# A change to a kernel

A Trainium2 kernel in raw Bass. Each change is traced through the code before it is run; then its result is given, and at the end why.

## The inputs

The reference program's inputs, by name, type and shape:

~~~text
x: float32 [16, 64, 512]
ctx_4096: float32 [16, 64, 512]
pos_BxS2: int32 [16, 64]
mask_BxSxS2_ik0: int32 [16, 64, 64]
L0_xattn_Wq: float32 [64, 64]
L0_xattn_bq: float32 [64]
L0_xattn_Wk: float32 [64, 64]
L0_xattn_bk: float32 [64]
L0_xattn_Wv: float32 [64, 64]
L0_xattn_bv: float32 [64]
L0_xattn_Wo: float32 [64, 64]
L0_xattn_bo: float32 [64]
L0_ffn_gate_w: float32 [512, 8]
L0_ffn_expert_w: float32 [8, 512, 512]
L1_ffn_gate_w: float32 [512, 8]
L1_ffn_up_w: float32 [512, 1024]
L1_ffn_down_w: float32 [1024, 512]
L1_ffn_fc1_w: float32 [512, 256]
L1_ffn_fc2_w: float32 [256, 512]
L1_ffn_expert_w: float32 [256, 256]
L1_ffn_ln_gamma: float32 [512]
L1_ffn_ln_beta: float32 [512]
L2_xattn_Wq: float32 [512, 4096]
L2_xattn_Wk: float32 [512, 1024]
L2_xattn_Wv: float32 [512, 1024]
L2_xattn_Wo: float32 [4096, 512]
L2_ffn_weight: float32 [512, 512]
L2_ffn_bias: float32 [512]
L2_ffn_centroids: float32 [64, 512]
L2_ffn_assignments: int32 [512]
L3_xattn_Wq: float32 [512, 512]
L3_xattn_bq: float32 [512]
L3_xattn_Wk: float32 [512, 512]
L3_xattn_bk: float32 [512]
L3_xattn_Wv: float32 [512, 512]
L3_xattn_bv: float32 [512]
L3_xattn_interference: float32 [16, 4, 4]
L3_xattn_amp: float32 [1]
L3_xattn_Wo: float32 [512, 512]
L3_xattn_bo: float32 [512]
L3_ffn_c1_w: float32 [16, 512]
L3_ffn_c2_w: float32 [1792, 16]
L3_ffn_w1: float32 [1792, 512]
L3_ffn_w2t: float32 [1792, 512]
~~~

## The kernel

This version passes the check below. Parts that the changes do not touch are left out, as marked.

~~~python
from contextlib import ExitStack
import numpy as np
import concourse.bass as bass
from concourse import mybir
F32 = mybir.dt.float32
F32R = mybir.dt.float32r
I32 = mybir.dt.int32
U32 = mybir.dt.uint32
ALU = mybir.AluOpType
ACT = mybir.ActivationFunctionType
AX = mybir.AxisListType.X
P = 128
B, S, D = 16, 64, 512
NT = B * S // P
# ... lines 15 to 35 left out
def constants():
    k = np.arange(P)
    parts = {
        "ident": np.eye(P),
# ... lines 40 to 63 left out
def lay_out(i):
# ... lines 65 to 73 left out
    a = {"x": chunked(x), "c": chunked(c), "ct": chunked(c.T), "const": constants()[0]}
# ... lines 75 to 108 left out
X, XT, CT, C, CONST = 0, 4096, 8192, 12288, 16384
CONST_AT = constants()[1]
NCONST = (max(b for _, b in CONST_AT.values()) + 7) // 8 * 8
SMALL = CONST + NCONST
# ... lines 113 to 125 left out
class Machine:
    def __init__(self, nc, ctx, dram, out):
        self.nc, self.ctx, self.dram, self.out = nc, ctx, dram, out
        self.at = (nc.sbuf_base + 31) // 32 * 32
        self.A = self.buf("arena", 0, R)
        self.plain, self.split, self.words = None, None, 0
        self.bank = ctx.enter_context(nc.psum_tensor("banks", [P, 8, 512], F32))
        self.spare, self.fresh = [], 156
        self.vector_self, self.vector_own = self.sem("vector_self"), 0
        self.half_set, self.var_done, self.rstd_done, self.xn_done = (
            self.sem(n) for n in ("half_set", "var_done", "rstd_done", "xn_done"))
        self.turned, self.xt_done = self.sem("turned"), self.sem("xt_done")
    def sem(self, name, total=None):
        if self.fresh:
            self.fresh -= 1
            s = Sem(self.ctx.enter_context(self.nc.semaphore(name)), 0, total)
        else:
            old = self.spare.pop(0)
            s = Sem(old.sem, old.base + old.total, total)
        if total:
            self.spare.append(s)
        return s
    def buf(self, name, at, words, dtype=F32):
        assert at + words <= WORDS and at % 8 == 0
        return self.nc.alloc_sbuf_tensor_at(name, [P, words], dtype, offset=self.at + 4 * at)
    def use(self, name, words, split=0):
        self.words = words
        self.plain = self.buf(name, R, words)
        self.split = self.buf(name + "_split", R + words, split, F32R) if split else None
    def f(self, at, n, *shape):
        if at < R:
            t = self.A[:, at:at + n]
        elif at < R + self.words:
            t = self.plain[:, at - R:at - R + n]
        else:
            return self.r(at, n, *shape).bitcast(F32)
        return shaped(t, shape)
    def r(self, at, n, *shape):
        at -= R + self.words
        assert at >= 0
        return shaped(self.split[:, at:at + n], shape)
    def const(self, name):
        lo, hi = CONST_AT[name]
        return self.A[:, CONST + lo:CONST + hi]
    def load(self, sp, to, src, sem, part=P):
        sp.dma_start(self.f(to, src.shape[-1])[0:part, :], src).then_inc(sem.sem, 16)
    def own(self, v, ins):
        ins.then_inc(self.vector_self.sem, 1)
        self.vector_own += 1
        v.wait_ge(*self.vector_self(self.vector_own))
    def moments(self, v, norm, t):
        f = self.f
        self.own(v, v.bn_stats(f(STAT + 6 * t, 6), f(X + t * D, D)))
        ins = v.bn_aggr(f(MEAN + 2 * t, 2), f(STAT + 6 * t, 6))
        if t % 4 == 3:
            self.own(v, ins)
            var = f(MEAN + 2 * (t - 3), 8, 4, 2)[:, :, 1]
            v.tensor_scalar(f(RSTD + t - 3, 4), var, EPS, None, ALU.add).then_inc(self.var_done.sem, 1)
    def rsqrt(self, g, norm):
        if norm == 0:
            g.wait_ge(*self.half_set(1))
        for h in range(2):
            self.rsqrt_half(g, norm, h)
    def rsqrt_half(self, g, norm, h):
        f = self.f
        g.wait_ge(*self.var_done(2 * norm + h + 1))
        g.tensor_tensor(f(RSTD + 4 * h, 4), f(RSTD + 4 * h, 4), f(HALVES, 4), ALU.pow).then_inc(self.rstd_done.sem, 1)
    def scale(self, v, norm, xn):
        f = self.f
        for t in range(NT):
            if t % 4 == 0:
                v.wait_ge(*self.rstd_done(2 * norm + t // 4 + 1))
            v.tensor_scalar(f(xn + t * D, D), f(X + t * D, D), f(MEAN + 2 * t, 1), f(RSTD + t, 1), ALU.subtract,
                            ALU.mult).then_inc(self.xn_done.sem, 1)
def mm(pe, dst, lhsT, rhs, k=0, n=1):
    return pe.matmul(dst, lhsT=lhsT, rhs=rhs, start=(k == 0), stop=(k == n - 1))
def mm3(pe, dst, lhsT, rhs, k, n):
# ... lines 203 to 208 stand in the diff
    return s
def spread(t, count, step, n):
    return bass.AP(t.tensor, t.offset, [list(t.ap[0]), [step, count], [1, n]])
def attn0(m):
    f, A, bank, dram = m.f, m.A, m.bank, m.dram
    m.use("window", 2 * NT * KW + (1 + WIN) * D, 2 * WIN * D)
    K0, V0 = R, R + NT * KW
    TOP, PROD = V0 + NT * KW, CT
    DOTS = TOP + D
    ATT = DOTS + WIN * D
    AV, SLOTS, SUM = DOTS, 8, PROD + 2048
    seltr = m.buf("selt_split", CT, NT * P, F32R)
    w0_in, const_in = m.sem("w0_in", 16), m.sem("const_in", 16)
    x_in, c_in = [m.sem(f"x_in{h}", 16) for h in range(2)], [m.sem(f"c_in{h}", 16) for h in range(2)]
    pads_set, proj_mm, proj_out = (m.sem(n, k) for n, k in (("pads_set", 5), ("proj_mm", 24), ("proj_out", 24)))
    prod_v, prod_g, dots_mm, dots_out, max_done = (
        m.sem(n, k) for n, k in (("prod_v", 48), ("prod_g", 48), ("dots_mm", 128), ("dots_out", 16), ("max", 16)))
    sub_done, exp_done, sum_mm, sum_done, att_done, hi_done, low_done = (
        m.sem(n, 4) for n in ("sub", "exp0", "sum_mm", "sum_done", "att", "att_hi", "att_low"))
    selt_done, wide_mm, av_done, pair_done, out_mm = (
        m.sem(n, k) for n, k in (("selt_done", 1), ("wide_mm", 64), ("av_done", 64), ("pair_done", 32), ("out0_mm", 32)))
    add_done = m.sem("add0_done", NT)
    ON_V, ON_G = ((0, 2), (4, 6), (7,)), (1, 3, 5)
    Q_BANK = {0: 0, 2: 1, 4: 2, 6: 3, 7: 4}
    TURN = (0, 2, 1, 4, 6, 3, 7, 5)
    PAIRS = ((0, 2), (1, 3), (4, 6), (5, 7))
    todo = ([("k", t) for t in range(NT)] + [("v", t) for t in range(4)] + [("q", t) for t in range(NT)]
            + [("v", t) for t in range(4, NT)])
    place, ring = {}, 0
    for what, t in todo:
        if what == "k" and t < 5:
            place[what, t] = t
        elif what == "q" and t in Q_BANK:
            place[what, t] = Q_BANK[t]
        else:
            place[what, t], ring = 5 + ring % 3, ring + 1
    cuts = [slice(c * P, (c + 1) * P) for c in range(4)]
    scale0 = HD0 ** -0.5
    bias0 = f(W0 + 4 * P, 4)
    dots = f(DOTS, WIN * D, WIN, D)
    hi, lo = m.r(ATT, WIN * D, WIN, D), m.r(ATT + WIN * D, WIN * D, WIN, D)
    def over_w(at, cut):
        return f(at, D)[:, cut].unsqueeze(1).broadcast_to([P, WIN, P])
    def sync(sp):
        m.load(sp, W0, dram["w0"], w0_in)
        for h in range(2):
            m.load(sp, C + h * 2048, dram["c"][:, h * 2048:(h + 1) * 2048], c_in[h])
        for h in range(2):
            m.load(sp, X + h * 2048, dram["x"][:, h * 2048:(h + 1) * 2048], x_in[h])
        m.load(sp, CONST, dram["const"], const_in)
    def tensor(pe):
        pe.wait_ge(*w0_in(16))
        for n, (what, t) in enumerate(todo):
            b = place[what, t]
            earlier = [i for i in range(n) if place[todo[i]] == b]
            if earlier:
                pe.wait_ge(*proj_out(earlier[-1] + 1))
            if what == "q":
                pe.wait_ge(*m.xn_done(t + 1))
            else:
                pe.wait_ge(*c_in[t // 4](16))
            mm(pe, bank[:, b, :], f(W0 + "qkv".index(what) * P, P),
               f((XT if what == "q" else C) + t * D, D)).then_inc(proj_mm.sem, 1)
        pe.wait_ge(*const_in(16))
        pe.wait_ge(*proj_out(24))
        at = CONST + CONST_AT["selw"][0] + P - 16
        begun = set()
        for w in range(WIN):
            if w >= 3:
                pe.wait_ge(*max_done(w - 2))
            for t in TURN:
                if t in ON_G:
                    pe.wait_ge(*prod_g(w * 3 + ON_G.index(t) + 1))
                else:
                    pe.wait_ge(*prod_v(w * 3 + [t in ts for ts in ON_V].index(True) + 1))
                sel = A[:, at - 16 * (t % 2):at - 16 * (t % 2) + 32]
                second = (w, t // 2) in begun
                begun.add((w, t // 2))
                pe.matmul(bank[t // 2 * 32:t // 2 * 32 + 32, 5 + w % 3, :], lhsT=sel, rhs=f(PROD + t * D, D),
                          start=not second, stop=second).then_inc(dots_mm.sem, 1)
        for c, cut in enumerate(cuts):
            pe.wait_ge(*exp_done(c + 1))
# ... lines 291 to 296 stand in the diff
            p = k // 8
            pe.wait_ge(*pair_done(k + 1))
            if k % 8 == 0 and p >= 2:
                pe.wait_ge(*add_done(2 * (p - 1)))
            for i in range(2):
                s = mm(pe, bank[:, 4 + p % 2 * 2 + i, :], f(W0 + 3 * P, P), f(AV + (2 * k % SLOTS * 2 + i) * D, D),
                       k % 8, 8)
            s.then_inc(out_mm.sem, 1)
        for n in range(4 * WIN):
            p, w = n // WIN, n % WIN
            if n >= 2:
                pe.wait_ge(*av_done(n - 1))
            for x, part in enumerate((hi, lo)):
                for i, t in enumerate(PAIRS[p]):
                    rows = slice(t // 2 * 32, t // 2 * 32 + 32)
                    s = pe.matmul(bank[:, n % 2 * 2 + i, :], lhsT=seltr[rows, t * P:(t + 1) * P], rhs=part[rows, w, :],
                                  start=x == 0, stop=x == 1)
            s.then_inc(wide_mm.sem, 1)
            if n % 2 and n >= 5:
                to_out((n - 5) // 2)
        to_out(30)
        to_out(31)
    def vector(v):
        def scale(t):
            if t % 4 == 0:
                v.wait_ge(*m.rstd_done(t // 4 + 1))
            v.tensor_scalar(f(XT + t * D, D), f(X + t * D, D), f(MEAN + 2 * t, 1), f(RSTD + t, 1), ALU.subtract,
                            ALU.mult).then_inc(m.xn_done.sem, 1)
        def top(w):
            v.wait_ge(*dots_out(w + 1))
            if w:
                v.wait_ge(*max_done(w))
            else:
                v.wait_ge(*pads_set(5))
            v.tensor_tensor(f(TOP, D), bank[:, 5 + w % 3, :], f(TOP, D), ALU.max).then_inc(max_done.sem, 1)
        v.wait_ge(*x_in[0](16))
        for t in range(4):
            m.moments(v, 0, t)
        v.wait_ge(*x_in[1](16))
        m.moments(v, 0, 4)
        for t in range(4):
            scale(t)
        for t in range(5, NT):
            m.moments(v, 0, t)
        for t in range(4, NT):
            scale(t)
        v.wait_ge(*pads_set(4))
        for w in range(WIN):
            for i, ts in enumerate(ON_V):
                t, n = ts[0], len(ts)
                if w == 0:
                    v.wait_ge(*proj_out(todo.index(("q", ts[-1])) + 1))
                else:
                    v.wait_ge(*dots_mm(NT * (w - 1) + TURN.index(ts[-1]) + 1))
                step = ts[-1] - t
                v.tensor_tensor(spread(f(PROD + t * D, D), n, step * D, D), bank[:, Q_BANK[t]:Q_BANK[t] + n, :],
                                spread(f(K0 + t * KW + w, D), n, step * KW, D), ALU.mult).then_inc(prod_v.sem, 1)
                if i == 1 and w:
                    top(w - 1)
        top(WIN - 1)
        v.wait_ge(*max_done(WIN))
        for cut in cuts:
            v.tensor_tensor(dots[:, :, cut], dots[:, :, cut], over_w(TOP, cut), ALU.subtract).then_inc(sub_done.sem, 1)
        def divide(c):
            v.wait_ge(*sum_mm(c + 1))
            v.reciprocal(f(SUM, D)[:, cuts[c]], bank[:, c, 0:P]).then_inc(sum_done.sem, 1)
            v.wait_ge(*sum_done(c + 1))
            v.tensor_tensor(dots[:, :, cuts[c]], dots[:, :, cuts[c]], over_w(SUM, cuts[c]), ALU.mult).then_inc(att_done.sem, 1)
        def low(c):
            v.wait_ge(*hi_done(c + 1))
            v.tensor_tensor(lo[:, :, cuts[c]], dots[:, :, cuts[c]], hi[:, :, cuts[c]].bitcast(F32),
                            ALU.subtract).then_inc(low_done.sem, 1)
# ... lines 369 to 416 left out
    def scalar(act):
# ... lines 418 to 430 left out
        act.activation(seltr[:, :], f(CONST + CONST_AT["selt"][0], NT * P), ACT.Copy).then_inc(selt_done.sem, 1)
# ... lines 432 to 443 left out
def gate_turn(m, pe, rows_done, turned, to):
    pe.wait_ge(*rows_done(2))
    for t in range(NT):
        s = pe.transpose(m.bank[:, 7, t * E0:(t + 1) * E0], m.f(to + t * P, P)[0:E0, :], m.const("ident")[0:E0, 0:E0])
    s.then_inc(turned.sem, 1)
def ffn0(m):
    f, r, A, bank, dram = m.f, m.r, m.A, m.bank, m.dram
# ... lines 451 to 507 left out
    def vector(v):
# ... lines 509 to 533 left out
        for j, weight in ((0, TMP + 8), (1, TMP)):
            m.own(v, v.tensor_tensor(pick[j], m.const("iota8").unsqueeze(2).broadcast_to([P, E0, NT]),
# ... lines 536 to 582 left out
def attn1(m):
    f, A, bank, dram = m.f, m.A, m.bank, m.dram
# ... lines 585 to 611 left out
    def tensor(pe):
        pe.wait_ge(*start)
        pe.wait_ge(*lat_in(16))
        for j in range(NL):
            for k in range(NL):
                s = mm(pe, bank[:, 6 + j, :], f(EXT + k * LAT1 + j * P, P), f(FC2 + k * D, D), k, NL)
# ... lines 618 to 625 left out
        for t in range(NT):
            if t >= 2:
                pe.wait_ge(*kv_done(t - 1))
            for c in range(DC):
                s = mm(pe, bank[:, 2 + t % 2, 0:P], f(KET + c * N + t * P, P), f(CT + c * N + t * P, P), c, DC)
            s.then_inc(kv_mm.sem, 1)
        for t in range(NT):
            at = CONST + CONST_AT["selw"][0] + P - 16 - 16 * (t % 2)
            pe.wait_ge(*xe_done(t + 1))
            s = mm(pe, bank[t // 2 * 32:t // 2 * 32 + 32, 4, :], A[:, at:at + 32], f(XN + t * D, D), t % 2, 2)
        s.then_inc(sums_mm.sem, 1)
        pe.wait_ge(*rsum_done(1))
        def widen(t):
            at = CONST + CONST_AT["selt"][0] + t * P
            if t >= 2:
                pe.wait_ge(*q_done(t - 1))
            mm(pe, bank[:, t % 2, :], A[:, at:at + P], f(KE, D)).then_inc(wide_mm.sem, 1)
        def mix(c, k):
            if k == 0 and c >= 2:
                pe.wait_ge(*mix_out(c - 1))
            s = mm(pe, bank[:, 5 - c % 2, :], f(FC1T + k * D + c * P, P), f(PROD1 + k * D, D), k, NL)
# ... lines 647 to 651 left out
        for t in range(NT):
# ... lines 653 to 657 left out
            mm(pe, bank[:, 6 + t % 2, :], f(KV + t * P, P), f(XN + t * D, D)).then_inc(o_mm.sem, 1)
            mix(t // NL, t % NL)
    def vector(v):
# ... lines 661 to 668 left out
        for t in range(NT):
            v.wait_ge(*kv_mm(t + 1))
            v.scalar_tensor_tensor(f(KV + t * P, P), bank[:, 2 + t % 2, 0:P], f(KSUM + t, 1), m.const("block8"),
# ... lines 672 to 738 left out
def ffn1(m):
    f, bank, dram = m.f, m.bank, m.dram
# ... lines 741 to 752 left out
    lat_mm, lat_out, down_mm = (m.sem(f"ffn1_{n}", NT) for n in ("lat_mm", "lat", "down_mm"))
# ... lines 754 to 762 left out
    def tensor(pe):
# ... lines 764 to 784 left out
        def latent(t):
            if t >= 4:
                pe.wait_ge(*lat_out(t - 3))
# ... lines 788 to 819 left out
    def vector(v):
# ... lines 821 to 853 left out
        def total(t):
            y = y_of(t)
            v.wait_ge(*lat_out(t + 1))
# ... lines 857 to 881 left out
        for t in range(4, NT):
            total(t)
            if t > 4:
                normal(t - 1)
            if t > 5:
                final(t - 2)
        normal(NT - 1)
        final(NT - 2)
        final(NT - 1)
    def scalar(act):
        act.wait_ge(*start)
        for t in range(NT):
            act.wait_ge(*m.turned(8 + t + 1))
            act.activation(xs[0][:, :, t * P:(t + 1) * P], bank[:, t % 4, :].rearrange("p (c n) -> p c n", c=DC),
                           ACT.Copy).then_inc(m.xt_done.sem, 1)
        gate_rows(m, act, gate_mm, 0, rows_done, ROWS)
        def relu(n):
            act.wait_ge(*up_mm(n + 1))
            if n >= 2:
                act.wait_ge(*h_lo(n - 1))
            act.activation(f(SQ[n % 2], HALF), bank[:, n % 4, :], ACT.Relu).then_inc(relu_out.sem, 1)
        def h_high(n):
            act.wait_ge(*sq_out(n + 1))
            if n == 0:
                act.wait_ge(*gate_turned(1))
            act.activation(hs[0][:, n % NU1, :], f(SQ[n % 2], HALF), ACT.Copy).then_inc(h_hi.sem, 1)
        def latent(t):
            act.wait_ge(*lat_mm(t + 1))
            act.wait_ge(*rw_done(1))
            if t == 3:
                act.wait_ge(*beta_done(NT))
            act.activation(y_of(t), bank[:, 4 + t % 4, :], ACT.Copy, scale=f(RW + t, 1)).then_inc(lat_out.sem, 1)
        for h in range(2):
            for n in range(h * NU1, (h + 1) * NU1):
                relu(n)
                if n % NU1:
                    h_high(n - 1)
            h_high((h + 1) * NU1 - 1)
            for t in range(4 * h, 4 * h + 4):
                latent(t)
    def pool(g):
        def h_low(n):
            g.wait_ge(*h_hi(n + 1))
            g.tensor_tensor(hs[1][:, n % NU1, :], f(SQ[n % 2], HALF), hs[0][:, n % NU1, :].bitcast(F32),
                            ALU.subtract).then_inc(h_lo.sem, 1)
        def beta(t):
            x = f(X + t * D, D)
            g.tensor_tensor(x, x, f(BETA, D), ALU.add).then_inc(beta_done.sem, 1)
        def rstd(t):
            g.wait_ge(*ln_var(2 * t + 2))
            g.tensor_tensor(f(RSTD + t, 1), f(RSTD + t, 1), f(HALVES, 1), ALU.pow).then_inc(ln_rstd.sem, 1)
        def gamma(t):
            y = y_of(t)
            g.wait_ge(*ln_y(t + 1))
            g.tensor_tensor(y, y, f(LN1, D), ALU.mult).then_inc(ln_g.sem, 1)
        g.wait_ge(*ln1_in(32))
        for n in range(NU1):
            h_low(n)
            g.wait_ge(*m.xn_done(16 + n + 1))
            beta(n)
        for t in range(4):
            rstd(t)
            if t:
                gamma(t - 1)
        gamma(3)
        for n in range(NU1, 2 * NU1):
            h_low(n)
        m.rsqrt_half(g, 4, 0)
        for t in range(4, NT):
            rstd(t)
            if t > 4:
                gamma(t - 1)
        gamma(NT - 1)
        m.rsqrt_half(g, 4, 1)
    m.end = x_done(NT)
    return tensor, vector, scalar, pool, sync
def group_uses():
    uses = [("k", 0, h, 0) for h in range(2)] + [("q", 0, q, 0) for q in range(QH2)]
    for g in range(G2):
        nxt = g + 1 < G2
        uses += [("q", g, q, 1) for q in range(QH2)] + [("v", g, h, 0) for h in range(2)]
        uses += [("k", g + 1, 0, 0)] * nxt + [("a", g, 0, j) for j in range(4)]
        uses += [("q", g + 1, 0, 0)] * nxt + [("o", g, t, 0) for t in range(4)]
        uses += [("q", g + 1, 1, 0), ("q", g + 1, 2, 0)] * nxt + [("a", g, 1, j) for j in range(4)]
        uses += [("q", g + 1, 3, 0), ("k", g + 1, 1, 0)] * nxt + [("o", g, t, 1) for t in range(4)]
    return uses
def attn2(m):
    f, r, bank, dram, nc = m.f, m.r, m.bank, m.dram, m.nc
    STG_Q, STG_O, STG_KV = R, R + 2048, R + 4096
    QT, SC = XT, C + 2048
    PT, COS, SIN, MK, MNEG, VN = (R + 6144 + x for x in (0, 2048, 3072, 4096, 5120, 6144))
    KT = CONST + CONST_AT["selt"][0]
    POS, WRAP = PT, PT + 1024
    ROT, QC = C, C + 1024
    SPLIT = R + 13312
    m.use("grouped", 13312, 20480)
    XTS, WQS, WOS, ATS = SPLIT, SPLIT + 8192, SPLIT + 12288, SPLIT + 16384
    LQ, LA = DC * QH2 * D2, QH2 * HALF
    scale2 = D2 ** -0.5
    NB = 4
    uses = group_uses()
    at_use = {u: n for n, u in enumerate(uses)}
    turns = [u for u in uses if u[0] in "kq"]
    at_turn = {u: n for n, u in enumerate(turns)}
    by_vector = [u for u in uses if u[0] != "v"]
    at_vector = {u: n for n, u in enumerate(by_vector)}
    rope_in, pos_in, mask_in, q_in, kv_in, o_in = (m.sem(f"attn2_{n}_in") for n in ("rope", "pos", "mask", "q", "kv", "o"))
    xlo, pos_set, rope_mm, rope_out = (
        m.sem(f"attn2_{n}") for n in ("xlo", "onehot", "rope_mm", "rope_out"))
    use_mm, score_mm, turn_mm = m.sem("attn2_use_mm"), m.sem("attn2_score_mm"), m.sem("attn2_turn_mm")
    bank_v, bank_a = m.sem("attn2_bank_v"), m.sem("attn2_bank_a")
    rot_copied, rot_sin, rot_add = m.sem("attn2_rot"), m.sem("attn2_sin"), m.sem("attn2_rot_add")
    score_read, sub_done, exp_done, sum_done, att_done, turn_out = (
        m.sem(f"attn2_{n}") for n in ("score_read", "sub", "exp", "sum", "att", "turn_out"))
    at_hi, wq_hi, wq_lo, wq_lo0, wo_hi, wo_lo = (
        m.sem(f"attn2_{n}") for n in ("at_hi", "wq_hi", "wq_lo", "wq_lo0", "wo_hi", "wo_lo"))
    start = m.end
    xs = [r(XTS + x * DC * N, DC * N, DC, N) for x in (0, 1)]
    wqs = [r(WQS + x * LQ, LQ) for x in (0, 1)]
    wos = [r(WOS + x * LQ, LQ) for x in (0, 1)]
    ats = [r(ATS + x * LA, LA, QH2, HALF) for x in (0, 1)]
    def vector_has(e, u):
        e.wait_ge(*bank_v(at_vector[u] + 1))
    def group_load(sp, g, lo, hi, to, sem):
        sp.dma_start(f(to, hi - lo), dram["attn2"][g, :, lo:hi]).then_inc(sem.sem, 16)
    def sync(sp):
        sp.wait_ge(*start)
        m.load(sp, STG_KV, dram["rope"], rope_in)
        sp.dma_start(f(POS, N).bitcast(I32), dram["pos"]).then_inc(pos_in.sem, 16)
        sp.dma_start(f(MK, N).bitcast(I32), dram["mask"]).then_inc(mask_in.sem, 16)
        group_load(sp, 0, 0, 2048, STG_Q, q_in)
        sp.wait_ge(*rope_mm(4))
        group_load(sp, 0, 2048, 3072, STG_KV, kv_in)
        group_load(sp, 0, 3072, 5120, STG_O, o_in)
        sp.wait_ge(*wq_lo0(1))
        group_load(sp, 1, 0, 2048, STG_Q, q_in)
        for g in range(G2 - 1):
            sp.wait_ge(*use_mm(at_use["o", g - 1, 3, 1] + 1 if g else 6))
            group_load(sp, g + 1, 2048, 3072, STG_KV + (g + 1) % 2 * 1024, kv_in)
            sp.wait_ge(*wo_lo(g + 1))
            group_load(sp, g + 1, 3072, 5120, STG_O, o_in)
            if g + 2 < G2:
# ... lines 1024 to 1035 stand in the diff
            for h in range(2):
                for c in range(MAXPOS // P):
                    s = mm(pe, bank[:, 4 + 2 * j + h, :], f(STG_KV + c * 2 * D2 + j * D2, D2),
                           f(XT + c * N + h * HALF, HALF), c, MAXPOS // P)
                s.then_inc(rope_mm.sem, 1)
        pe.wait_ge(*rope_out(4))
        pe.wait_ge(*xlo(NT))
        def take(u):
            n = at_use[u]
            if n >= NB:
                old = uses[n - NB]
                if old[0] == "v":
                    pe.wait_ge(*bank_a(2 * old[1] + old[2] + 1))
                else:
                    vector_has(pe, old)
            return bank[:, n % NB, :]
        def k_rows(g, h):
            to = take(("k", g, h, 0))
            for c in range(DC):
                s = mm(pe, to, f(STG_KV + g % 2 * 1024 + c * D2, D2), f(CT + c * N + h * HALF, HALF), c, DC)
            s.then_inc(use_mm.sem, 1)
        def q_rows(g, q, h, between=None):
            to = take(("q", g, q, h))
            for c in range(DC):
                s = mm3(pe, to, [w[:, c * QH2 * D2 + q * D2:][:, 0:D2] for w in wqs],
                        [x[:, c, h * HALF:(h + 1) * HALF] for x in xs], c, DC)
                if c == DC - 1:
                    s.then_inc(use_mm.sem, 1)
                if between:
                    between(c)
        def v_rows(g, h):
            to = take(("v", g, h, 0))
            for t in range(4):
                for c in range(DC):
                    s = mm(pe, to[:, t * P:(t + 1) * P], f(CT + c * N + (4 * h + t) * P, P),
                           f(STG_KV + g % 2 * 1024 + DC * D2 + c * D2, D2), c, DC)
            s.then_inc(use_mm.sem, 1)
        def score(h, c):
            for bb, hp in [(bb, hp) for bb in range(8) for hp in range(2)][4 * c:4 * c + 4]:
                at = (bb // 2 * 4 + hp * 2 + bb % 2) * 64
                s = mm(pe, bank[:, 4 + at // 512, at % 512:at % 512 + 64],
                       f(QT + ((8 * h + bb) * QH2 + 2 * hp) * S, 2 * S), f(KT + (8 * h + bb) * S, S))
            if c == 3:
                s.then_inc(score_mm.sem, 1)
        def turn(g, h):
            for k in range(2):
                pe.wait_ge(*att_done(2 * g + h + 1))
                if 2 * g + h:
                    pe.wait_ge(*turn_out(2 * (2 * g + h - 1) + k + 1))
                for j in range(4):
                    s = pe.transpose(bank[:, 6 + k, j * P:(j + 1) * P], f(SC + h * 1024 + (4 * k + j) * P, P),
                                     m.const("ident"))
                s.then_inc(turn_mm.sem, 1)
        def apply(g, h):
            for k in range(2):
                pe.wait_ge(*bank_a(2 * g + h + 1))
                pe.wait_ge(*turn_out(2 * (2 * g + h) + k + 1))
                pair = [take(("a", g, h, 2 * k + b2)) for b2 in range(2)]
                for bp in (2 * k, 2 * k + 1):
                    for b2, to in enumerate(pair):
                        rows = slice(b2 * 64, b2 * 64 + 64)
                        s = mm(pe, to[:, (bp % 2) * 256:(bp % 2 + 1) * 256], f(VN + (4 * h + bp) * P, P)[rows, :],
                               f(PT + h * 1024 + bp * 256, 256)[rows, :])
                        if bp % 2:
                            s.then_inc(use_mm.sem, 1)
        def output(g, t, h):
            vector_has(pe, ("a", g, h, 1 if t < 2 else 3))
            to = take(("o", g, t, h))
            for q in range(QH2):
                s = mm3(pe, to, [x[:, q, t * P:(t + 1) * P] for x in ats], [w[:, q * D:(q + 1) * D] for w in wos], q, QH2)
            s.then_inc(use_mm.sem, 1)
        pe.wait_ge(*kv_in(16))
# ... lines 1108 to 1151 left out
    def vector(v):
# ... lines 1153 to 1167 left out
        for c in range(MAXPOS // P):
            v.tensor_scalar(f(XT + c * N, N), f(POS, N), m.const("posid")[:, c:c + 1], None,
# ... lines 1170 to 1308 left out
            if nxt:
                rotary(("k", g + 1, 0, 0))
            apply_high(g, 0)
            if nxt:
                rotary(("q", g + 1, 0, 0))
            exps(g, 1)
            if nxt:
                rotary(("q", g + 1, 1, 0))
            turn(g, 1)
            if nxt:
                rotary(("q", g + 1, 2, 0))
            act.wait_ge(*use_mm(at_use["o", g, 3, 0] + 1))
            apply_high(g, 1)
            if nxt:
                rotary(("q", g + 1, 3, 0))
                rotary(("k", g + 1, 1, 0))
    def pool(g_):
        def rotary(u):
            i, h = at_turn[u], u[2] if u[0] == "k" else u[3]
            rot = f(ROT + i % 2 * HALF, HALF)
            g_.wait_ge(*rot_copied(i + 1))
            g_.tensor_tensor(rot, rot, f(SIN + h * HALF, HALF), ALU.mult).then_inc(rot_sin.sem, 1)
        def divide(g, h):
            rows, tot = f(SC + h * 1024, 1024, 16, 64), f(SOFT + 32 * h + 16, 16)
            g_.wait_ge(*sum_done(2 * g + h + 1))
            g_.tensor_tensor(rows, rows, tot.unsqueeze(2).broadcast_to([P, 16, 64]), ALU.mult).then_inc(att_done.sem, 1)
        g_.wait_ge(*start)
        for u in uses[0:6]:
            rotary(u)
        for g in range(G2):
            nxt = g + 1 < G2
            rotary(("q", g, 0, 1))
            rotary(("q", g, 1, 1))
            divide(g, 0)
            rotary(("q", g, 2, 1))
            rotary(("q", g, 3, 1))
            if nxt:
                g_.wait_ge(*wq_hi(g + 2))
                g_.tensor_tensor(wqs[1], f(STG_Q, LQ), wqs[0].bitcast(F32), ALU.subtract).then_inc(wq_lo.sem, 1)
                rotary(("k", g + 1, 0, 0))
                rotary(("q", g + 1, 0, 0))
            divide(g, 1)
            if nxt:
                for q in range(1, QH2):
                    rotary(("q", g + 1, q, 0))
                rotary(("k", g + 1, 1, 0))
    m.end = bank_v(len(by_vector))
    return tensor, vector, scalar, pool, sync
W3, WO3, SM3 = R, R + 31744, R + 8192
C1S, C1H = W0, W0 + 384
def ffn2(m):
    f, bank, dram = m.f, m.bank, m.dram
    WT, CENT, XN = R + 12288, C + 2048, R + 19456
    DT, ASG, AHOT, RSEL, ONES, YD, QSEL = (R + 14336 + 512 * j for j in range(7))
    YS = (YD, QSEL + 256)
    m.use("dense", 33856)
    w_in, cent_in, asg_in = m.sem("ffn2_w_in"), m.sem("ffn2_cent_in"), m.sem("ffn2_assign_in")
    m.w3_in, m.wo3_in, m.sm3_in = m.sem("attn3_w_in"), m.sem("attn3_wo_in"), m.sem("attn3_small_in")
    ahot_done, dots_mm, sub_done, exp_done = (
        m.sem(f"ffn2_{n}") for n in ("ahot", "dots_mm", "sub", "exp"))
    hit_done, count_mm, csel_done, rsel_mm, rsel_done = (
        m.sem(f"ffn2_{n}") for n in ("hit", "count_mm", "csel", "rsel_mm", "rsel"))
    dense_mm, y_done, sel_done, x_done = (m.sem(f"ffn2_{n}") for n in ("dense_mm", "y", "sel", "x"))
    start = m.end
    m.ONES = ONES
    def sync(sp):
        sp.wait_ge(*start)
        m.load(sp, WT, dram["ffn2"][:, 0:DC * D], w_in)
        m.load(sp, CENT, dram["ffn2"][:, DC * D:], cent_in)
        m.load(sp, W3, dram["attn3"], m.w3_in)
        m.load(sp, WO3, dram["wo3"], m.wo3_in)
# ... lines 1380 to 1385 stand in the diff
            if t >= 4:
                pe.wait_ge(*m.xt_done(24 + t - 3))
            turn4(m, pe, t % 4, f(XN + t * D, D)).then_inc(m.turned.sem, 1)
        pe.wait_ge(*m.xt_done(24 + NT))
        pe.wait_ge(*cent_in(16))
        pe.wait_ge(*w_in(16))
        for t in range(NT):
            for c in range(DC):
                s = mm(pe, bank[:, 7, t * NCL:(t + 1) * NCL], f(XT + c * N + t * P, P), f(CENT + c * NCL, NCL), c, DC)
        s.then_inc(dots_mm.sem, 1)
        pe.wait_ge(*hit_done(1))
        for t in range(NT):
            s = mm(pe, bank[0:NCL, 6, 0:1], f(DT + t * NCL, NCL), f(ONES, 1), t, NT)
        s.then_inc(count_mm.sem, 1)
        pe.wait_ge(*csel_done(1))
        pe.wait_ge(*ahot_done(1))
        mm(pe, bank[:, 5, :], f(QSEL + 32, P)[0:NCL, :], f(AHOT, D)[0:NCL, :]).then_inc(rsel_mm.sem, 1)
        for t in range(NT):
            if t >= 4:
                pe.wait_ge(*y_done(t - 3))
            for c in range(DC):
                s = mm(pe, bank[:, t % 4, :], f(XT + c * N + t * P, P), f(WT + c * D, D), c, DC)
            s.then_inc(dense_mm.sem, 1)
    def vector(v):
        v.wait_ge(*start)
        for t in range(NT):
            m.moments(v, 5, t)
        m.scale(v, 5, XN)
        v.wait_ge(*asg_in(16))
        v.memset(f(ONES, P), 1.0)
        m.own(v, v.tensor_copy(f(ASG, D), f(ASG, D).bitcast(I32)))
        m.own(v, v.tensor_scalar(f(AHOT, D), f(ASG, D), 0.0, float(NCL), ALU.is_lt, ALU.mult))
        m.own(v, v.tensor_tensor(f(ASG, D), f(ASG, D), f(AHOT, D), ALU.add))
        m.own(v, v.tensor_scalar(f(ASG, D), f(ASG, D), 0.0, float(NCL - 1), ALU.max, ALU.min))
        v.tensor_scalar(f(AHOT, D), f(ASG, D), m.const("posid")[:, 0:1], None, ALU.is_equal).then_inc(ahot_done.sem, 1)
        dt, top8 = f(DT, 512, NT, NCL), f(QSEL, NT)
        wide8 = top8.unsqueeze(2).broadcast_to([P, NT, NCL])
        b7 = bank[:, 7, :].rearrange("p (t n) -> p t n", t=NT)
        v.wait_ge(*dots_mm(1))
        m.own(v, v.tensor_reduce(top8, b7, axis=AX, op=ALU.max))
        v.tensor_tensor(dt, b7, wide8, ALU.subtract).then_inc(sub_done.sem, 1)
        v.wait_ge(*exp_done(1))
        m.own(v, v.tensor_reduce(top8, dt, axis=AX, op=ALU.add))
        m.own(v, v.reciprocal(top8, top8))
        m.own(v, v.tensor_tensor(dt, dt, wide8, ALU.mult))
        v.tensor_scalar(dt, dt, 0.01, None, ALU.is_gt).then_inc(hit_done.sem, 1)
        v.wait_ge(*hit_done(1))
        m.own(v, v.tensor_reduce(top8, dt, axis=AX, op=ALU.max))
        v.wait_ge(*count_mm(1))
        m.own(v, v.tensor_scalar(f(QSEL + 16, 1)[0:NCL, :], bank[0:NCL, 6, 0:1], 0.0, None, ALU.is_gt))
        v.tensor_scalar(f(QSEL + 32, P)[0:NCL, :], f(ONES, P)[0:NCL, :], f(QSEL + 16, 1)[0:NCL, :], None,
                        ALU.mult).then_inc(csel_done.sem, 1)
        for t in range(NT):
            y, x = f(YS[t % 2], D), f(X + t * D, D)
            v.wait_ge(*dense_mm(t + 1))
            v.tensor_tensor(y, bank[:, t % 4, :], f(CENT + DC * NCL, D), ALU.add).then_inc(y_done.sem, 1)
            v.wait_ge(*sel_done(t + 1))
            v.scalar_tensor_tensor(x, y, f(QSEL + t, 1), x, ALU.mult, ALU.add).then_inc(x_done.sem, 1)
            v.wait_ge(*x_done(t + 1))
            m.moments(v, 6, t)
    def scalar(act):
        act.wait_ge(*start)
        for t in range(NT):
            act.wait_ge(*m.turned(24 + t + 1))
            act.activation(f(XT, DC * N, DC, N)[:, :, t * P:(t + 1) * P], bank[:, t % 4, :].rearrange(
                "p (c n) -> p c n", c=DC), ACT.Copy).then_inc(m.xt_done.sem, 1)
        act.wait_ge(*sub_done(1))
        act.activation(f(DT, 512), f(DT, 512), ACT.Exp, scale=10.0).then_inc(exp_done.sem, 1)
        act.wait_ge(*rsel_mm(1))
        act.activation(f(RSEL, D), bank[:, 5, :], ACT.Copy).then_inc(rsel_done.sem, 1)
    def pool(g):
        m.rsqrt(g, 5)
        g.wait_ge(*rsel_done(1))
        for t in range(NT):
            y = f(YS[t % 2], D)
            g.wait_ge(*y_done(t + 1))
            g.tensor_tensor(y, y, f(RSEL, D), ALU.mult).then_inc(sel_done.sem, 1)
            if t % 4 == 3:
                m.rsqrt_half(g, 6, t // 4)
    m.end = x_done(NT)
    return tensor, vector, scalar, pool, sync
def attn3(m):
    f, A, bank, dram = m.f, m.A, m.bank, m.dram
    FW, MIX, SI, BQK, BVB, BVS = R + 24576, R + 11296, R + 8736, R + 8760, R + 6144, R + 6656
    QT, KT, VN, OT, XN = R + 12288, R + 16384, C, R + 20480, R + 20480
    VX, PT, QX, PR, VD, W1 = R + 24576, R + 26624, R + 28672, CT, XT, R
    UN = 8
    NU = DC * UN
    scale3 = 8 ** -0.5
    m.w1_in, vd_in = m.sem("ffn3_w1_in"), m.sem("attn3_vd_in")
    mix_done, fold_mm, fold_out, bias_mm, bias_out = (
        m.sem(f"attn3_{n}") for n in ("mix", "fold_mm", "fold_out", "bias_mm", "bias_out"))
    row_mm, row_out, vn_mm, vn_out, bo_done = (
        m.sem(f"attn3_{n}") for n in ("row_mm", "row_out", "vn_mm", "vn_out", "bo"))
    qx_done, kx_done, vx_done, score_mm, score_read, exp_done = (
        m.sem(f"attn3_{n}") for n in ("qx", "kx", "vx", "score_mm", "score_read", "exp"))
    sum_done, att_done, turn_mm, turn_out, o_mm, kept = (
        m.sem(f"attn3_{n}") for n in ("sum", "att", "turn_mm", "turn_out", "o_mm", "kept"))
    m.c1_in = m.sem("ffn3_c1_in")
    start = m.end
    def sync(sp):
        m.load(sp, C1S, dram["c1"], m.c1_in)
        sp.wait_ge(*row_out(16))
        sp.wait_ge(*vn_out(NT))
        m.load(sp, W1, dram["w1"], m.w1_in)
        for T in range(DC):
            if T:
                sp.wait_ge(*vx_done(4 * T))
            for rep in range(2):
                for b2 in range(2):
                    dst = f(VD, 16 * P, NT, 2, P)[rep * S:(rep + 1) * S, :, b2, :]
# ... lines 1497 to 1502 stand in the diff
        for w in range(3):
            for c in range(DC):
                n = w * DC + c
                if n >= 4:
                    pe.wait_ge(*fold_out(n - 3))
                for T in range(DC):
                    s = mm(pe, bank[:, n % 4, T * P:(T + 1) * P], f(W3 + w * 2048 + T * D + c * P, P), f(MIX + T * P, P))
                s.then_inc(fold_mm.sem, 1)
        for j in range(8):
            mm(pe, bank[:, 6, j:j + 1], f(MIX + j % DC * P, P), f(SM3 + j, 1))
        for T in range(DC):
            s = mm(pe, bank[:, 7, T * P:(T + 1) * P], f(BVB + T * P, P), f(MIX + T * P, P))
        s.then_inc(bias_mm.sem, 1)
        pe.wait_ge(*bias_out(2))
        def feature_rows(w, src, first):
            for i in range(DC * 2):
                T, h, n = i // 2, i % 2, first + i
                free_bank(n)
                for c in range(DC):
                    s = mm(pe, bank[:, n % 8, :], f(FW + w * 2048 + c * D + T * P, P), f(src + c * N + h * HALF, HALF),
                           c, DC)
                s.then_inc(row_mm.sem, 1)
        def free_bank(n):
            if n >= 24:
                pe.wait_ge(*m.xt_done(32 + n - 23))
            elif n >= 16:
                pe.wait_ge(*vn_out(n - 15))
            elif n >= 8:
                pe.wait_ge(*row_out(n - 7))
        feature_rows(1, CT, 0)
        for t in range(NT):
            free_bank(8 + t)
            for c in range(DC):
                s = mm(pe, bank[:, t, :], f(CT + c * N + t * P, P), f(FW + 4096 + c * D, D), c, DC)
            s.then_inc(vn_mm.sem, 1)
        for t in range(NT):
            free_bank(16 + t)
            pe.wait_ge(*m.xn_done(40 + t + 1))
            turn4(m, pe, t, f(XN + t * D, D)).then_inc(m.turned.sem, 1)
        pe.wait_ge(*m.xt_done(32 + NT))
        feature_rows(0, XT, 24)
        pe.wait_ge(*row_out(16))
        def score(i):
            qx, kx = QX + i % 2 * 1024, QX + i % 2 * 1024 + 512
            pe.wait_ge(*qx_done(i + 1))
            pe.wait_ge(*kx_done(i + 1))
            if i >= 2:
                pe.wait_ge(*score_read(i - 1))
            for b2 in range(2):
                for mp in range(2):
                    to = bank[:, i % 2 * 2 + b2, :].rearrange("p (h m k) -> p h m k", h=4, m=2)[:, :, mp, :]
                    s = mm(pe, to, f(qx + (b2 * 4 + 2 * mp) * S, P), f(kx + b2 * 256, 256, 4, S))
            s.then_inc(score_mm.sem, 1)
        def turn(i):
            pe.wait_ge(*att_done(i + 1))
            if i:
                pe.wait_ge(*turn_out(2 * i))
            for k in range(2):
                for h in range(4):
                    s = pe.transpose(bank[:, 4 + k, h * P:(h + 1) * P], f(PR + i % 4 * 1024 + (k * 4 + h) * P, P),
                                     m.const("ident"))
                s.then_inc(turn_mm.sem, 1)
        def times_v(i):
            T, u = i // UN, i % UN
            pe.wait_ge(*turn_out(2 * i + 2))
            pe.wait_ge(*vx_done(4 * T + u // 2 + 1))
            if i >= 2:
                pe.wait_ge(*kept(i - 1))
            for b2 in range(2):
                for h in range(4):
                    s = mm(pe, bank[32 * h:32 * h + 32, 6 + i % 2, b2 * P:(b2 + 1) * P],
# ... lines 1574 to 1582 left out
    def vector(v):
        v.wait_ge(*m.sm3_in(16))
        m.own(v, v.tensor_scalar(f(SI, 16), f(SM3 + 12, 16), 0.1, f(SM3 + 28, 1), ALU.mult, ALU.mult))
        for T in range(DC):
            mix = f(MIX + T * P, P)
            m.own(v, v.tensor_tensor(mix.rearrange("p (a b) -> p a b", b=M3),
                                     m.const("block4").rearrange("p (a b) -> p a b", b=M3),
                                     f(SI + 4 * T, M3).unsqueeze(1).broadcast_to([P, P // M3, M3]), ALU.mult))
            v.tensor_tensor(mix, mix, m.const("ident"), ALU.add)
# ... lines 1592 to 1612 left out
        def keep(i):
# ... lines 1614 to 1616 left out
            odd = m.const("is_odd")
# ... lines 1618 to 1629 left out
    def scalar(act):
# ... lines 1631 to 1651 left out
        def prepare(i):
# ... lines 1653 to 1656 left out
            for k in range(M3):
                s = act.activation(f(QX + i % 2 * 1024, 512, 2, M3, S)[:, :, k, :], q, ACT.Copy,
                                   scale=m.const("is_m")[:, k:k + 1])
# ... lines 1660 to 1677 left out
    def pool(g):
# ... lines 1679 to 1683 left out
        def keys(i):
# ... lines 1685 to 1687 left out
            g.tensor_tensor(f(QX + i % 2 * 1024 + 512, 512, 2, 4, S),
                            f(KT + T * N + u * P, P, 2, S).unsqueeze(2).broadcast_to([P, 2, 4, S]),
                            m.const("is_h").unsqueeze(1).unsqueeze(3).broadcast_to([P, 2, 4, S]),
                            ALU.mult).then_inc(kx_done.sem, 1)
        def values(T, q):
# ... lines 1693 to 1695 left out
            g.tensor_tensor(f(VX + q * D, D).rearrange("p (f m) -> p f m", m=M3),
                            f(VD + q * D, D).rearrange("p (f m) -> p f m", m=M3),
                            m.const("m_half").unsqueeze(1).broadcast_to([P, P, M3]), ALU.mult).then_inc(vx_done.sem, 1)
# ... lines 1699 to 1718 left out
def ffn3(m):
    f, bank, dram = m.f, m.bank, m.dram
# ... lines 1721 to 1750 left out
    def tensor(pe):
        pe.wait_ge(*LAST)
        pe.wait_ge(*m.wo3_in(16))
        def project(t):
            if t >= 4:
                pe.wait_ge(*wo_add(t - 3))
            for c in range(DC):
                s = mm(pe, bank[:, t % 4, :], f(OT + c * N + t * P, P), f(WO3 + c * D, D), c, DC)
# ... lines 1759 to 1772 left out
        def inter(u):
# ... lines 1774 to 1776 left out
            mm(pe, bank[:, u % 2, 0:wd], low[0:96, t * P:(t + 1) * P], c2s[0:96, j * D:j * D + wd]).then_inc(inter_mm.sem, 1)
        def turn_h(w):
# ... lines 1779 to 1782 left out
            for k in range(wd // P):
                s = pe.transpose(bank[:, 4 + w % 2, k * P:(k + 1) * P], f(HS + w % 2 * D + k * P, P), m.const("ident"))
# ... lines 1785 to 1957 left out
    def pool(g):
# ... lines 1959 to 1975 left out
        for u in range(NU):
# ... lines 1977 to 1980 left out
            g.tensor_tensor(blocks, blocks, m.const("down32").unsqueeze(1).broadcast_to([P, nb, BLK]),
# ... lines 1982 to 1997 left out
def kernel(**inputs):
# ... lines 1999 to 2002 left out
    dram = {n: nc.dram_tensor(f"in_{n}", v.shape, mybir.dt.from_np(v.dtype), kind="ExternalInput").ap()
# ... lines 2004 to 2008 left out
~~~

## The check

Each version is built for the chip and then run in the instruction-level simulator with its race detector on. The run must end, and the outputs must be finite and agree with the reference within bounds. A version can fail by a data race, a semaphore race, a deadlock, NaN or inf, wrong values, a read of memory that it has not written, or a refusal by the build. The simulator fills memory that was never written with NaN and refuses most reads of bytes that still belong to an earlier tile.

## Change 1, to the kernel above

~~~diff
--- before.py
+++ after.py
@@ -203,6 +203,9 @@
     for x, (i, j) in enumerate(((0, 0), (0, 1), (1, 0))):
         s = pe.matmul(dst, lhsT=lhsT[i], rhs=rhs[j], start=(k == 0 and x == 0), stop=(k == n - 1 and x == 2))
     return s
+def stay_busy(m, pe, b, n):
+    for _ in range(n):
+        mm(pe, m.bank[:, b, 0:256], m.const("ident"), m.A[:, CONST:CONST + 256])
 def turn4(m, pe, b, src):
     for c in range(DC):
         s = pe.transpose(m.bank[:, b, c * P:(c + 1) * P], src[:, c * P:(c + 1) * P], m.const("ident"))
@@ -291,6 +294,7 @@
             for w in range(WIN):
                 s = mm(pe, bank[:, c, 0:P], m.const("ident"), dots[:, w, cut], w, WIN)
             s.then_inc(sum_mm.sem, 1)
+        stay_busy(m, pe, 7, 22)
         pe.wait_ge(*selt_done(1))
         pe.wait_ge(*low_done(4))
         def to_out(k):
@@ -1024,12 +1028,14 @@
                 sp.wait_ge(*wq_lo(g + 1))
                 group_load(sp, g + 2, 0, 2048, STG_Q, q_in)
     def tensor(pe):
+        stay_busy(m, pe, 4, 16)
         pe.wait_ge(*start)
         for t in range(NT):
             pe.wait_ge(*m.xn_done(24 + t + 1))
             if t >= 4:
                 pe.wait_ge(*xlo(t - 3))
             turn4(m, pe, t % 4, f(C + t * D, D)).then_inc(m.turned.sem, 1)
+        stay_busy(m, pe, 7, 18)
         pe.wait_ge(*pos_set(4))
         pe.wait_ge(*rope_in(16))
         for j in range(2):
@@ -1380,6 +1386,7 @@
         m.load(sp, SM3, dram["small3"], m.sm3_in)
         sp.dma_start(f(ASG, D).bitcast(I32), dram["assign"]).then_inc(asg_in.sem, 16)
     def tensor(pe):
+        stay_busy(m, pe, 6, 15)
         pe.wait_ge(*start)
         for t in range(NT):
             pe.wait_ge(*m.xn_done(32 + t + 1))
@@ -1497,6 +1504,7 @@
                     src = A[b2 * S:(b2 + 1) * S, VN:VN + NT * D].rearrange("p (t f) -> p t f", t=NT)
                     sp.dma_start(dst, src[:, :, T * P:(T + 1) * P]).then_inc(vd_in.sem, 16)
     def tensor(pe):
+        stay_busy(m, pe, 7, 18)
         pe.wait_ge(*start)
         pe.wait_ge(*mix_done(1))
         pe.wait_ge(*m.w3_in(16))
~~~

### Trace

1. The hunks, in order.
 - A new helper `stay_busy(m, pe, b, n)`: n fp32 matmuls, stationary `ident`, moving `A[:, CONST:CONST + 256]`, into `bank[:, b, 0:256]`, with no wait and no increment.
 - attn0: 22 into bank 7, after the sum matmuls.
 - attn2: 16 into bank 4 before `pe.wait_ge(*start)`, then 18 into bank 7 after the turns.
 - ffn2: 15 into bank 6 before `start`.
 - attn3: 18 into bank 7 before `start`.

2. Operands. `A` is F32 in SBUF, and the output is 256 fp32, half a bank, which is legal for TensorE. CONST holds at least ident (128) and selt (`NT * P` = 1024), so 256 columns lie inside it. Each `mm` has k=0, n=1, so start is set. The Trainium skill's PSUM page says `first_mm` clears bits over the whole 2 KiB bank, so no open accumulation group may live in the chosen bank. No semaphore count moves, so existing wait totals hold.

3. Are the constants loaded and stable? PE waits `const_in(16)` in attn0 before the first call. attn2 later reuses selt as `KT`, and the second 128 columns might fall there. attn2's KT writes follow k uses, whose `use_mm` comes later on PE than both calls. Before ffn2, PE has run the last score on KT. attn3 puts its own KT at R+16384. No race on the operand shows.

4. attn0, bank 7. It carried projections (drained by `proj_out(24)`) and dots for w % 3 == 2. Could a reader remain? `exp_done(4)` follows the `sub_done` work; vector issues its subtract after `max_done(WIN)`, and each `top(w)` waits `dots_out(w + 1)`. Both readers of bank 7 are finished. `divide` reads banks 0 to 3. The next PE writer of bank 7 is `to_out` with p odd, i = 1, starting afresh at k % 8 == 0. Closed by `pe.wait_ge(*exp_done(c + 1))` at c = 3.

5. ffn2, bank 6. In attn2 banks 6 and 7 hold the turns. The final `apply` waits `turn_out(2 * (2 * g + h) + k + 1)` for k = 0 and 1, covering the last turn, and `take` stays in banks 0 to 3. Bank 6 is free. The next use is `count_mm`, on PE itself with a start.

6. attn3, bank 7. ffn2 fills it with dots; vector reads it in `tensor_reduce(top8, b7, ...)` and the `b7` subtract, both before `hit_done`. PE waited `hit_done(1)`. The dense matmuls use t % 4. The later bias matmuls into bank 7 are PE's own. Nothing collides.

7. attn2, second call, bank 7. It follows `start`, which is ffn1's `x_done(NT)`; the turns use banks 0 to 3. The rope writes at j = 1, h = 1 reach bank 7 later on PE. Safe.

8. attn2, first call, bank 4, before `start`. Who used bank 4 last in ffn1? ScalarE: `act.activation(y_of(t), bank[:, 4 + t % 4, :], ...)`, then `lat_out`. For t = 4 this reads bank 4 and raises `lat_out` to 5. PE's printed guard in `latent(t)` is `if t >= 4: pe.wait_ge(*lat_out(t - 3))`: t = 4 waits 1, t = 5 waits 2, t = 7 waits 4. None waits 5. ScalarE issues its reads for t = 4 to 7 only after the second half's `h_high` calls.

9. Does anything else order that read before the new writes? `start` implies it, since `total(4)` waits `lat_out(5)` and leads to `x_done`, but the 16 matmuls stand ahead of that wait. PE's remaining ffn1 lines, with the `down_mm` work, are left out, so a `lat_out(5)` wait there is not excluded. On the printed lines the write is unordered against ScalarE's whole-bank read at t = 4. The PSUM page says TensorE against ScalarE on one bank × quadrant raises `PSUM_COLLISION`, and the write would also replace columns 0 to 255 of the latent if early.

10. Weighing. Four calls sit behind waits that drain their banks. The call into bank 4 ahead of `pe.wait_ge(*start)` does not, as printed: the highest visible `lat_out` wait is 4, and 5 is needed. A race detector would flag it whatever the timing; corrupted values would be the secondary effect. The doubt is the unprinted tail of ffn1's PE code. The forecast is a data race on bank 4.

Verdict before the run: it fails with a data race (chance of passing: 40 in 100).

### Result

The version failed with a data race.

~~~text
PsumBankConflict: PSUM bank conflict (core 0): PE WRITE(banks) and the earlier Activation READ(banks) both use PSUM bank 4, partitions 0-31, and nothing orders them: the earlier instruction is Activation instruction #159 and engine PE is only synchronized with Activation instructions through #158.
Prior Instruction I-4165 : ACT Activation wait:S[ffn1_rw]>=1 out=[dt.float32@arena_49_set+12288:[[19120, 128], [1, 512]]] in=[dt.float32@banks_set+2048:[[4096, 128], [1, 512]], 0, dt.float32@arena_49_set+18388:[[19120, 128], [1, 1]], 0] func=ActivationFunctionType.Copy  update:S[ffn1_lat]++1
Current Instruction I-4265 :  PE Matmult out=[dt.float32@banks_set+2048:[[4096, 128], [1, 256]]] in=[dt.float32@arena_49_set+16384:[[19120, 128], [1, 256]], dt.float32@arena_49_set+16384:[[19120, 128], [1, 128]]] start_tensor_calc=True stop_tensor_calc=True tile_size=(128, 128) tile_position=(0, 0) 
~~~

## Trying a fix

Steps 8 and 9 found this fault. The ACT read of bank 4, Activation #159, updates `ffn1_lat`; the PE write of 256 columns is the `stay_busy(m, pe, 4, 16)` ahead of `start`, with PE ordered only through #158. A repair has to supply `lat_out(5)` before that call. Moving it behind `start` would give up the early matmuls.

~~~diff
--- before.py
+++ after.py
@@ -756,4 +756,5 @@
         m.sem(f"ffn1_{n}", 2 * NU1) for n in ("up_mm", "relu", "sq", "h_hi", "h_lo"))
     lat_mm, lat_out, down_mm = (m.sem(f"ffn1_{n}", NT) for n in ("lat_mm", "lat", "down_mm"))
+    m.ffn1_lat = lat_out
     ln_var = m.sem("ffn1_ln_var", 2 * NT)
     ln_rstd, ln_y, ln_g, beta_done, x_done = (m.sem(f"ffn1_{n}", NT) for n in ("ln_rstd", "ln_y", "ln_g", "beta", "x"))
@@ -1029,4 +1030,5 @@
                 group_load(sp, g + 2, 0, 2048, STG_Q, q_in)
     def tensor(pe):
+        pe.wait_ge(*m.ffn1_lat(5))
         stay_busy(m, pe, 4, 16)
         pe.wait_ge(*start)
~~~

The fifth increment of `ffn1_lat` completes with the read at t = 4, so the writes to bank 4 come after it. Counts 6 to 8 come from the same engine in order, and no total changes. ScalarE needs nothing from attn2's PE code to reach it, so no cycle forms. The other four calls appear drained. What remains is a bank 4 use in ffn1's left-out lines, or a fault in a later call that this one hid. Chance of passing: 88 in 100.

The patched version passed the check.

The patched version passed, and was not run on a chip. The patch cures the fault with no more order than bank 4 needs: the fifth `lat_out` count is the read's own, and all 16 matmuls stay ahead of `pe.wait_ge(*start)`. It gives up their overlap with that read. The try says that a repair has to supply `lat_out(5)` before the call; that is the count for bank 4, and another bank would need a wait that covers the last accesses by other engines to that bank. No other printed place needs mending. The passing run finds no fault in the other four calls, though no run tested each alone.

## Why change 1 failed

The rule is the Trainium skill's PSUM page's: two engines on one bank × quadrant need ordering. Before the change `start`, which is `x_done(NT)`, supplied it, since `total` waits `lat_out(t + 1)` and attn2's PE code wrote no bank ahead of that wait.

A chip would be exposed too: that page gives `PSUM_COLLISION` and wrong reads if they overlap, and an early write would replace latent columns. No chip run is shown.

The trace in hindsight. The forecast was right. Steps 8 and 9 decided it, and both hold when recounted.

The result settles step 9's doubt: no left-out PE line in ffn1 orders that read. Step 4 rested partly on left-out scalar lines of attn0, for `exp_done` following `sub_done`. The four other calls stand untouched in the patched version, which passed, so the simulator has no objection to them.

To carry over. When warm-up matmuls are placed ahead of a phase's start wait, find the last access, read or write, that each other engine makes to the chosen PSUM bank in the earlier phases, and check that a wait PE has already passed covers it, on its own completion count or on a later one that implies it.
